# A change to a kernel

A Trainium2 kernel in raw Bass. Each change is traced through the code before it is run; then its result is given, and at the end why.

## The kernel

This version passes the check below. Parts that the changes do not touch are left out, as marked.

~~~python
import concourse.bass as bass
from concourse import mybir
from contextlib import ExitStack
F32 = mybir.dt.float32
I32 = mybir.dt.int32
BF16 = mybir.dt.bfloat16
ALU = mybir.AluOpType
ACT = mybir.ActivationFunctionType
AX = mybir.AxisListType.X
P = 128
B, S, D = 8, 256, 128
HALVES = S // P
ROW = S * D // P
# ... lines 14 to 26 left out
def row(b, n=ROW, at=0):
    return bass.ds(b * n + at, n if at == 0 else n)
def half(b, t):
    return bass.ds(b * ROW + t * D, D)
class Steps:
    def __init__(self, eng, sem, turn, per_turn):
        self.eng, self.sem, self.turn, self.per_turn, self.n = eng, sem, turn, per_turn, 0
# ... lines 34 to 39 left out
class Shared:
    def __init__(self, sem):
        self.sem, self.kept, self.turns = sem, {}, {}
    def take(self, stage, names, turns):
        if stage not in self.kept:
            self.kept[stage], self.turns[stage] = [self.sem(stage + "_" + n) for n in names], 0
        before = self.turns[stage]
        self.turns[stage] += turns
        return self.kept[stage], before
class Chip:
    pass
def allocate(nc, ctx):
    c = Chip()
    def sb(name, shape, dt=F32):
        return ctx.enter_context(nc.sbuf_tensor(name, shape, dt))
    c.X = sb("X", [P, B * ROW])
    c.Y = sb("Y", [P, B * ROW])
    c.ident = sb("ident", [P, P])
    c.identb = sb("identb", [P, P], BF16)
    c.causal = sb("causal", [P, P], BF16)
    c.bands = sb("bands", [P, 2 * P + WINDOW], BF16)
    c.shift = sb("shift", [P, P])
    c.carry = sb("carry", [P, P])
    c.headmask = sb("headmask", [P, P])
    c.headcol = sb("headcol", [P, NH])
    c.iota8 = sb("iota8", [P, HALVES, EXPERTS])
    c.neg_half = sb("neg_half", [P, 64])
    c.stats = sb("stats", [P, HALVES, 6])
    c.mv = sb("mv", [P, HALVES, 2])
    c.vareps = sb("vareps", [P, 32])
    c.rstd = sb("rstd", [P, 32])
    c.xn = sb("xn", [P, HALVES, D])
    c.xT = sb("xT", [P, S])
    c.next_row = sb("next_row", [P, HALVES, D])
    c.next_rowT = sb("next_rowT", [P, S])
# ... lines 75 to 81 stand in the diff
    c.probsT = sb("probsT", [P, 2, 512])
    c.recip = sb("recip", [P, 2, 32])
    c.ctx = sb("ctx", [P, HALVES, INNER])
    c.ctx2 = sb("ctx2", [P, HALVES, INNER])
    c.raw = sb("raw", [P, 4, 512])
    c.ctxT = sb("ctxT", [P, 8, S])
    c.wA = sb("wA", [P, 3 * INNER])
    c.wB = sb("wB", [P, 8 * D])
    c.wC = sb("wC", [P, 2 * FF])
    c.wD = sb("wD", [P, 3 * D])
    c.rope = sb("rope", [P, 4, HALVES, 2 * DH])
    c.ropes = sb("ropes", [P, 4, HALVES, DH])
    c.scl = sb("scl", [P, 4, DH])
    c.cols = sb("cols", [P, 32])
    c.colsA = sb("colsA", [P, 8 * DEPTH])
    c.rows = sb("rows", [P, 4, D])
    c.big = sb("big", [P, 2 * EXPERTS * 512])
    c.sq = sb("sq", [P, 2, 512])
    c.turnA = sb("turnA", [P, 2, 512])
    c.turnB = sb("turnB", [P, 2, 512])
    c.qk = sb("qk", [P, HALVES, 2, INNER])
    c.ss = sb("ss", [P, HALVES, 32])
    c.rs = sb("rs", [P, 3, HALVES, 32])
    c.v1 = sb("v1", [P, HALVES, D + 4])
    c.kvblock = sb("kvblock", [P, D + NH])
    c.hT = sb("hT", [P, 3, S])
    c.onehotT = sb("onehotT", [EXPERTS, S])
    c.bottom = sb("bottom", [EXPERTS, D])
    c.ints = sb("ints", [P, 64], I32)
    c.newton = sb("newton", [P, 3, 64])
    c.small = sb("small", [P, 16, HALVES * EXPERTS])
    c.bank = [ctx.enter_context(nc.psum_tensor(f"bank{i}", [P, 512], F32)) for i in range(8)]
    return c
def setup(nc, sem, c, io):
    loaded, zeroed, built = sem("x_loaded"), sem("consts_zeroed"), sem("consts_built")
    with nc.Block() as block:
        @block.sync
        def _(sp):
            for b in range(B):
                sp.dma_start(c.X[:, b * ROW:(b + 1) * ROW].rearrange("p (t d) -> p t d", t=HALVES),
                             io["x"][b].rearrange("(t p) d -> p t d", p=P)).then_inc(loaded, 16)
            sp.dma_start(c.headmask[:, :], io["headmask"]).then_inc(loaded, 16)
            sp.dma_start(c.headcol[:, :], io["headcol"]).then_inc(loaded, 16)
            sp.wait_ge(loaded, 16 * (B + 2))
# ... lines 126 to 132 stand in the diff
            v.memset(c.v1[:, :, :], 1.0)
            v.memset(c.hT[:, :, :], 1.0)
            last = v.memset(c.probsT[:, :, :], 0.0)
            last.then_inc(zeroed, 1)
        @block.gpsimd
        def _(pool):
            pool.wait_ge(zeroed, 1)
            def where(tile, n, keep, base, mult, step, fill):
                return pool.affine_select(out=tile, in_=tile, pattern=[[step, n]], compare_op=keep, fill=fill,
                                          base=base, channel_multiplier=mult)
            where(c.ident[:, :], P, ALU.not_equal, 0, 1, -1, 1.0)
            where(c.identb[:, :], P, ALU.not_equal, 0, 1, -1, 1.0)
            where(c.shift[:, :], P, ALU.not_equal, 1, 1, -1, 1.0)
            where(c.carry[:, :], P, ALU.not_equal, 1 - P, 1, -P, 1.0)
            where(c.causal[:, :], P, ALU.is_ge, 0, 1, -1, MASKED)
            first_half, second_half = c.bands[:, 0:P], c.bands[:, P:2 * P + WINDOW]
            where(first_half, P, ALU.is_ge, 0, 1, -1, MASKED)
            other = where(second_half, P + WINDOW, ALU.is_ge, WINDOW, 1, -1, MASKED)
            other.then_inc(built, 1)
            pool.wait_ge(built, 1)
            where(first_half, P, ALU.is_ge, WINDOW, -1, 1, MASKED)
            where(second_half, P + WINDOW, ALU.is_ge, 0, -1, 1, MASKED)
            pool.iota(c.small[:, 0, :].bitcast(I32), pattern=[[0, HALVES], [1, EXPERTS]], base=0,
                      channel_multiplier=0).then_inc(built, 1)
            pool.wait_ge(built, 2)
            pool.tensor_copy(c.iota8[:, :, :], c.small[:, 0, :].bitcast(I32).rearrange("p (t e) -> p t e", t=HALVES))
LN_STEPS = 2
class Norm:
    def __init__(self, c, src, gain=None, stage="norm", turns=B, bank=6):
        self.c, self.src, self.gain, self.bank = c, src, gain, c.bank[bank]
        names = ("var_ready", "rstd_ready", "xn_ready", "xT_in_psum", "xT_ready")
        (self.var_ready, self.rstd_ready, self.xn_ready, self.xT_in_psum,
         self.xT_ready), self.before = c.shared.take(stage, names, turns)
    def source(self, b, t):
        if self.src is None:
            return self.c.xn[:, t, :]
        return self.src[:, half(b, t)]
    def vector(self, v, b, step, turn=None):
        c, turn = self.c, (b if turn is None else turn) + self.before
# ... lines 172 to 180 left out
        for t in range(HALVES):
            last = v.tensor_scalar(c.xn[:, t, :], self.source(b, t), c.mv[:, t, 0:1], c.rstd[:, t:t + 1],
                                   ALU.subtract, ALU.mult)
        last.then_inc(self.xn_ready, 1)
    def pool(self, g, turn):
        c, turn = self.c, turn + self.before
        g.wait_ge(self.var_ready, turn + 1)
        g.tensor_tensor(c.rstd[:, 0:HALVES], c.vareps[:, 0:HALVES], c.neg_half[:, 0:HALVES],
# ... lines 189 to 192 left out
    def transpose(self, pe, turn):
        c, turn = self.c, turn + self.before
        pe.wait_ge(self.xn_ready, turn + 1)
        for t in range(HALVES):
            last = pe.transpose(self.bank[:, t * P:(t + 1) * P], c.xn[:, t, :], c.ident[:, :])
# ... lines 198 to 201 left out
        c, turn = self.c, turn + self.before
# ... lines 203 to 208 left out
class Core:
# ... lines 210 to 218 left out
        self.at, n = [], 0
# ... lines 220 to 225 left out
    def scores(self, pe, turn, h):
        c = self.c
        out = c.bank[h % 2]
        at = 0
        for t in range(HALVES):
            q, k = self.operands(h)
            first = self.blocks[t][0]
            k0 = first[0] * P + first[1]
# ... lines 234 to 246 left out
        for i, (t, kt, k0, kn, at) in enumerate(self.at):
# ... lines 248 to 266 left out
        turn = turn + self.before
# ... lines 268 to 279 left out
        c, H, turn = self.c, self.heads, turn + self.before
# ... lines 281 to 304 left out
    def normalise(self, v, turn, group):
# ... lines 306 to 311 left out
        for t in range(HALVES):
            dst = c.ctx[:, t, group * n * (w - 1):(group + 1) * n * (w - 1)].rearrange("p (h w) -> p h w", h=n)
            last = v.tensor_tensor(dst, src[:, t, :, 0:w - 1],
                                   rec[:, t, :].unsqueeze(2).broadcast_to((P, n, w - 1)), ALU.mult)
        last.then_inc(self.ctx_ready, 1)
    def scalar(self, a, turn):
        c, H, turn = self.c, self.heads, turn + self.before
# ... lines 319 to 331 left out
class NarrowHeads:
# ... lines 333 to 340 left out
        self.at = (0, self.span[0])
# ... lines 342 to 378 left out
        c, turn = self.c, turn + self.before
# ... lines 380 to 394 left out
    def pick_q(self, v, turn, h):
        c = self.c
        v.tensor_scalar(c.qT[:, 1 + h % 4, :], c.qT[:, 0, :], c.headcol[:, h:h + 1], None,
                        ALU.mult).then_inc(self.q_alone, 1)
    def vector(self, v, turn):
        c, turn = self.c, turn + self.before
# ... lines 401 to 415 left out
        for t in range(HALVES):
            last = v.tensor_copy(c.ctx[:, t, 0:D].rearrange("p (h d) -> p h d", h=NH),
                                 rec[:, t, :].unsqueeze(2).broadcast_to((P, NH, HD)))
# ... lines 419 to 421 left out
        v.tensor_tensor(c.ctxT[:, 0, :], c.bank[4][:, 0:S], c.ctxT[:, 1, :], ALU.mult).then_inc(self.ctxT_ready, 1)
# ... lines 423 to 431 left out
        c, turn = self.c, turn + self.before
# ... lines 433 to 513 left out
def add_rows(v, step, x, b, more, bias=None):
    first = v.tensor_tensor(x[:, row(b)], x[:, row(b)], more, ALU.add)
    if bias is None:
        return first
    step.after(first)
    halves = x[:, row(b)].rearrange("p (t d) -> p t d", t=HALVES)
    return v.tensor_tensor(halves, halves, bias.unsqueeze(1).broadcast_to((P, HALVES, D)), ALU.add)
NEWTON_STEPS = 11
def rsqrt(v, step, c, x, y, part=None):
    n = x.shape[-1]
    ints, a, b, y2 = c.ints[:, 0:n], c.newton[:, 0, 0:n], c.newton[:, 1, 0:n], c.newton[:, 2, 0:n]
    if part != 1:
        step.after(v.tensor_scalar(ints, x.bitcast(I32), 1, None, ALU.logical_shift_right))
        step.after(v.tensor_scalar(a.bitcast(I32), ints, -1.0, MAGIC, ALU.mult, ALU.add))
    newton = ((a, b), (b, a), (a, y))
    for src, dst in newton if part is None else (newton[0:1], newton[1:])[part]:
        step.after(v.tensor_tensor(y2, src, src, ALU.mult))
        step.after(v.scalar_tensor_tensor(out=y2, in0=y2, scalar=-0.5, in1=x, op0=ALU.mult, op1=ALU.mult))
        step.after(v.scalar_tensor_tensor(out=dst, in0=y2, scalar=1.5, in1=src, op0=ALU.add, op1=ALU.mult))
def experts(nc, sem, c, name, io, x, gated):
# ... lines 534 to 551 left out
    def over(col):
        return col.unsqueeze(2).broadcast_to((P, HALVES, EXPERTS))
    with nc.Block() as block:
# ... lines 555 to 620 left out
        def _(a):
            a.wait_ge(loaded, all_loaded)
            a.activation(c.cols[:, 30:31], c.neg_half[:, 0:1], ACT.Silu if gated else ACT.Relu)
# ... lines 624 to 643 left out
        def _(v):
            v.wait_ge(loaded, all_loaded)
            def hottest(step, src, top_k, dst):
                step.after(v.tensor_reduce(top_k, src, AX, ALU.max))
                step.after(v.tensor_tensor(equal, src, over(top_k), ALU.is_equal))
                step.after(v.scalar_tensor_tensor(out=cand, in0=equal, scalar=-float(EXPERTS), in1=c.iota8[:, :, :],
                                                  op0=ALU.mult, op1=ALU.add))
                step.after(v.tensor_reduce(top[:, 5, :], cand, AX, ALU.min))
                step.after(v.tensor_tensor(dst, cand, over(top[:, 5, :]), ALU.is_equal))
            with v.Fori(0, B) as b:
# ... lines 654 to 657 left out
                if gated:
                    step.after(v.tensor_copy(logits, psum))
                    hottest(step, logits, top[:, 0, :], best1)
                    step.after(v.scalar_tensor_tensor(out=rest, in0=best1, scalar=MASKED, in1=logits, op0=ALU.mult,
# ... lines 662 to 665 left out
                    step.after(v.tensor_scalar(top[:, 4, :], top[:, 3, :], 0.5, 0.5, ALU.mult, ALU.add))
                    step.after(v.tensor_scalar(top[:, 5, :], top[:, 3, :], -0.5, 0.5, ALU.mult, ALU.add))
                    step.after(v.tensor_tensor(weight, best1, over(top[:, 4, :]), ALU.mult))
                    step.after(v.tensor_tensor(tmp, best2, over(top[:, 5, :]), ALU.mult))
                    step.after(v.tensor_tensor(weight, weight, tmp, ALU.add))
                    share = weight
                else:
                    step.after(v.tensor_tensor(logits, psum, c.rows[:, 0, 0:EXPERTS].unsqueeze(1)
                                               .broadcast_to((P, HALVES, EXPERTS)), ALU.add))
# ... lines 675 to 680 left out
                def gather(e):
                    v.wait_ge(down_in_psum, b * EXPERTS + e + 1)
                    src = c.bank[4 + e % 2]
                    for t in range(HALVES):
                        part, acc = src[:, t * D:(t + 1) * D], c.ctx[:, t, 0:D]
                        if e == 0:
                            last = v.tensor_scalar(acc, part, share[:, t, e:e + 1], None, ALU.mult)
                        else:
                            last = v.scalar_tensor_tensor(out=acc, in0=part, scalar=share[:, t, e:e + 1], in1=acc,
                                                          op0=ALU.mult, op1=ALU.add)
                    last.then_inc(acc_done, 1)
                    v.wait_ge(acc_done, b * EXPERTS + e + 1)
                for e in range(EXPERTS):
                    if gated:
# ... lines 695 to 697 left out
                        v.tensor_tensor(hidden[:, e % 2, :], c.sq[:, e % 2, :], c.bank[2 * (e % 2) + 1][:, :],
                                        ALU.mult).then_inc(hidden_ready, 1)
# ... lines 700 to 702 left out
                halves = x[:, row(b)].rearrange("p (t d) -> p t d", t=HALVES)
                step.after(v.tensor_tensor(halves, halves, c.ctx[:, :, 0:D], ALU.add))
                if not gated:
                    v.wait_ge(bias_in_psum, b + 1)
                    step.after(v.tensor_tensor(x[:, row(b)], x[:, row(b)], c.bank[7][:, S:2 * S], ALU.add))
# ... lines 708 to 710 left out
def linear_attention(nc, sem, c, name, io, x):
# ... lines 712 to 724 left out
    with nc.Block() as block:
# ... lines 726 to 764 left out
        def _(a):
            a.activation(c.cols[:, 30:31], c.neg_half[:, 0:1], ACT.Exp)
# ... lines 767 to 774 left out
        def _(v):
            v.wait_ge(loaded, 64)
            with v.Fori(0, B) as b:
# ... lines 778 to 793 left out
                v.tensor_tensor(c.kvblock[:, 0:D], c.bank[3][:, 0:D], c.headmask[:, :], ALU.mult)
                v.tensor_scalar(c.kvblock[:, D:D + NH], c.headcol[:, :], c.bank[3][:, D:D + 1], None,
                                ALU.mult).then_inc(kv_ready, 1)
# ... lines 797 to 801 left out
                for t in range(HALVES):
                    last = v.tensor_tensor(c.ctx[:, t, 0:D].rearrange("p (h d) -> p h d", h=NH),
                                           num[:, t, 0:D].rearrange("p (h d) -> p h d", h=NH),
                                           den[:, t, :].unsqueeze(2).broadcast_to((P, NH, HD)), ALU.mult)
# ... lines 806 to 809 left out
def rotary_attention(nc, sem, c, name, io, x):
# ... lines 811 to 818 left out
    with nc.Block() as block:
# ... lines 820 to 844 left out
        def _(a):
            a.activation(c.cols[:, 30:31], c.neg_half[:, 0:1], ACT.Exp)
# ... lines 847 to 857 left out
        def _(v):
            v.wait_ge(loaded, 32)
            with v.Fori(0, B) as b:
# ... lines 861 to 874 left out
                halves = x[:, row(b)].rearrange("p (t d) -> p t d", t=HALVES)
                v.tensor_tensor(halves, halves, c.ctx[:, :, 0:D], ALU.add)
                step.end()
def rotate(v, src, straight, crossed, n, width, cos, sin):
# ... lines 879 to 881 left out
    def each(t):
        return t.unsqueeze(1).broadcast_to((P, n, t.shape[-1]))
    v.tensor_tensor(straight, src, each(cos), ALU.mult)
    v.tensor_tensor(crossed[:, :, 0:h], src[:, :, h:width], each(sin[:, 0:h]), ALU.mult)
    return v.tensor_tensor(crossed[:, :, h:width], src[:, :, 0:h], each(sin[:, h:width]), ALU.mult)
def latent_attention(nc, sem, c, name, io, x):
# ... lines 888 to 898 left out
    with nc.Block() as block:
# ... lines 900 to 936 left out
        def _(a):
            a.activation(c.cols[:, 30:31], c.neg_half[:, 0:1], ACT.Exp)
# ... lines 939 to 949 left out
        def _(v):
# ... lines 951 to 953 left out
            v.tensor_tensor(tiles[:, 8, :], c.bank[0][:, 3 * D:4 * D], c.headmask[:, :],
                            ALU.mult).then_inc(value_ready, 1)
            v.tensor_tensor(blocks[:, 0:3 * D].rearrange("p (n d) -> p n d", n=3),
                            c.bank[0][:, 0:3 * D].rearrange("p (n d) -> p n d", n=3),
                            c.headmask[:, :].unsqueeze(1).broadcast_to((P, 3, D)), ALU.mult)
            v.wait_ge(value_in_psum, 1)
            v.tensor_tensor(blocks[:, 3 * D:4 * D], c.bank[1][:, 0:D], c.headmask[:, :],
                            ALU.mult).then_inc(blocks_ready, 1)
            with v.Fori(0, B) as b:
# ... lines 963 to 970 left out
                step.after(v.tensor_scalar(ss, ss, 1.0 / HD, RMS_EPS, ALU.mult, ALU.add))
                rsqrt(v, step, c, ss, c.rs[:, 0, :, :].rearrange("p t h -> p (t h)"))
                for t in range(HALVES):
                    last = v.tensor_tensor(c.turnA[:, t, 0:2 * D].rearrange("p (h d) -> p h d", d=HD),
                                           c.bank[t][:, 0:2 * D].rearrange("p (h d) -> p h d", d=HD),
                                           c.rs[:, 0, t, :].unsqueeze(2).broadcast_to((P, 2 * NH, HD)), ALU.mult)
                step.after(last)
                for t in range(HALVES):
                    for which in range(2):
                        src = c.turnA[:, t, which * D:(which + 1) * D].rearrange("p (h d) -> p h d", d=HD)
                        dst = qk[:, t, 0] if which == 0 else src
                        last = v.tensor_tensor(dst, src, c.rows[:, 0, which * HD:(which + 1) * HD].unsqueeze(1)
                                               .broadcast_to((P, NH, HD)), ALU.mult)
# ... lines 984 to 993 left out
                v.tensor_tensor(x[:, row(b)], x[:, row(b)], c.bank[7][:, 0:S], ALU.add)
                step.end()
def norm_rows(nc, c):
    (var_ready, rstd_ready, step_v), before = c.shared.take("rows", ("var_ready", "rstd_ready", "steps"), B)
    with nc.Block() as block:
        @block.gpsimd
        def _(g):
            with g.Fori(0, B) as b:
                g.wait_ge(var_ready, before + b + 1)
                g.tensor_tensor(c.rstd[:, 0:HALVES], c.vareps[:, 0:HALVES], c.neg_half[:, 0:HALVES],
                                ALU.pow).then_inc(rstd_ready, 1)
        @block.vector
        def _(v):
            with v.Fori(0, B) as b:
                step = Steps(v, step_v, before + b, LN_STEPS)
                for t in range(HALVES):
                    last = v.bn_stats(c.stats[:, t, :], c.X[:, half(b, t)])
                step.after(last)
                v.memset(c.vareps[:, 30:31], 0.0)
                for t in range(HALVES):
                    last = v.bn_aggr(c.mv[:, t, :], c.stats[:, t, :])
                step.after(last)
                v.tensor_scalar(c.vareps[:, 0:HALVES], c.mv[:, :, 1], LN_EPS, None, ALU.add).then_inc(var_ready, 1)
                v.wait_ge(rstd_ready, before + b + 1)
                for t in range(HALVES):
                    v.tensor_scalar(c.Y[:, half(b, t)], c.X[:, half(b, t)], c.mv[:, t, 0:1], c.rstd[:, t:t + 1],
                                    ALU.subtract, ALU.mult)
                step.end()
def add_back(nc, c):
    with nc.Block() as block:
        @block.vector
        def _(v):
            v.tensor_tensor(c.X[:, :], c.X[:, :], c.Y[:, :], ALU.add)
QK_CHUNKS = 4
CHUNKS = 3 * INNER // 512
ROTATED = HALVES * QK_CHUNKS
CHUNK_ORDER = [(0, 0), (0, 4), (0, 1), (0, 2), (0, 5), (0, 3), (1, 0), (1, 4), (1, 1), (1, 2), (1, 5), (1, 3)]
QK_ORDER = [x for x in CHUNK_ORDER if x[1] < QK_CHUNKS]
PE_XT_SLOT, PE_CHUNK_SLOT = 0, 1
PE_CHUNK_SLOTS = {1 + j // 2: [j - j % 2, j - j % 2 + 1] for j in range(HALVES * CHUNKS)}
ACT_CHUNK_SLOTS = {1 + k: v for k, v in PE_CHUNK_SLOTS.items()}
DVE_ROTATE_SLOTS = {3: (0,), 4: (1, 2), 5: (3,), 6: (4,), 7: (5, 6), 8: (7,)}
DVE_RSQRT_SLOT = 9
PE_CTXT_SLOTS = {8: (0, 1), 9: (2, 3)}
COPY_CTXT_SLOTS = {9: (0, 1), 10: (2, 3)}
COPY_LAST_SLOT = 10
# ... lines 1040 to 1046 stand in the diff
SPAN = (P, P + WINDOW)
AT = (0, P)
FIRST_KEY = (0, P - WINDOW)
GROUPS_OF_2 = NH // 2
def windowed_transformers(nc, sem, c, name, io):
    w = io[name]
    names = ("attn_weights", "ff_weights", "tables_loaded", "tables_ready", "attn_added", "ff_added", "steps",
             "row_copied", "rowT_in_psum", "xT_ready", "chunk_in_psum", "chunk_copied", "chunk_squared",
             "straight_ready", "chunk_rotated", "sum_ready", "rs_ready", "first_half_scaled", "second_half_scaled", "qkT_in_psum",
             "qT_copied", "kT_copied", "scores_ready", "negmax_ready", "probs_ready", "probsT_in_psum",
             "probsT_ready", "ctx_in_psum", "recip_ready", "ctx_ready", "ctxT_in_psum", "ctxT_by_scalar",
             "ctxT_by_vector", "out_in_psum", "shifted_in_psum", "shifted_ready", "kept_ready", "ff_in_psum",
             "gelu_ready", "hidden_ready", "ff_out_in_psum", "ff_steps")
    s = Chip()
    (s.attn_weights, s.ff_weights, tables_loaded, s.tables_ready, s.attn_added, s.ff_added, s.steps,
     s.row_copied, s.rowT_in_psum, s.xT_ready, s.chunk_in_psum, s.chunk_copied, s.chunk_squared,
     s.straight_ready, s.chunk_rotated, s.sum_ready, s.rs_ready, s.first_half_scaled, s.second_half_scaled, s.qkT_in_psum,
     s.qT_copied, s.kT_copied, s.scores_ready, s.negmax_ready, s.probs_ready, s.probsT_in_psum,
     s.probsT_ready, s.ctx_in_psum, s.recip_ready, s.ctx_ready, s.ctxT_in_psum, s.ctxT_by_scalar,
     s.ctxT_by_vector, s.out_in_psum, s.shifted_in_psum, s.shifted_ready, s.kept_ready, s.ff_in_psum,
     s.gelu_ready, s.hidden_ready, s.ff_out_in_psum, ff_steps) = [sem(name + "_" + n) for n in names]
    ff_norm = Norm(c, None, (c.cols[:, 0:1], c.cols[:, 1:2]), "window_norm", 0, 4)
    wqkv, wo = c.wA[:, :], c.wB[:, :]
    w1, w2 = c.wC[:, :], c.wD[:, :]
    n_attn, n_ff = 16 * 3, 16 * 3
    vn, tn = HALVES * NH * (DH + 1), 8 * S
    V = (c.V, c.big[:, 0:vn].rearrange("p (t h e) -> p t h e", t=HALVES, h=NH))
    qT = (c.qT, c.big[:, vn:vn + tn].rearrange("p (k s) -> p k s", k=8))
    kT = (c.kT, c.big[:, vn + tn:vn + 2 * tn].rearrange("p (k s) -> p k s", k=8))
    ctx = (c.ctx, c.ctx2)
    at = vn + 2 * tn
    hT = (c.hT, c.big[:, at:at + 3 * S].rearrange("p (k s) -> p k s", k=3))
# ... lines 1079 to 1081 left out
    def scale(eng, t, w0, w1):
        n = (w1 - w0) * NH
        both = c.qk[:, t, w0:w1, :].rearrange("p w (h d) -> p (w h) d", d=DH)
        return eng.tensor_tensor(both, both, c.rs[:, 0, t, w0 * NH:w1 * NH].unsqueeze(2).broadcast_to((P, n, DH)),
                                 ALU.mult)
# ... lines 1087 to 1103 left out
        for (tq, tk, k0, kn, at, to) in blocks:
            last = pe.transpose(c.bank[2 + h % 2][0:kn, to:to + P], c.probs[:, h % 2, at:at + kn], c.ident[:, :])
        last.then_inc(s.probsT_in_psum, 1)
    def pe_weigh(pe, turn, j, h, first):
        group, w = h // 2, DH + 1
        pe.wait_ge(s.probsT_ready, turn * NH + h + 1)
        if h % 2 == 0 and not (first and group < 2):
            pe.wait_ge(s.ctx_ready, turn * GROUPS_OF_2 + group - 1)
        if h == 2 and first:
# ... lines 1113 to 1122 left out
    def pe_prepare(pe, q, slot, alone=False, start=False):
        if slot == PE_XT_SLOT:
            pe.wait_ge(s.row_copied, q + 1)
# ... lines 1126 to 1130 left out
            for t in range(HALVES):
                last = pe.transpose(c.bank[6][:, t * P:(t + 1) * P], c.next_row[:, t, :], c.ident[:, :])
            last.then_inc(s.rowT_in_psum, 1)
        for i in PE_CHUNK_SLOTS.get(slot, ()):
# ... lines 1135 to 1141 left out
        for i in PE_QKT_SLOTS.get(slot, ()):
# ... lines 1143 to 1157 left out
    def pe_finish(pe, turn, j, slot, alone=False):
        for i in PE_CTXT_SLOTS.get(slot, ()):
# ... lines 1160 to 1169 left out
                                        ctx[j][:, t, at:at + P], c.ident[:, :])
            last.then_inc(s.ctxT_in_psum, 1)
        if slot == PE_OUT_SLOT:
            pe.wait_ge(s.ctxT_by_scalar, (turn + 1) * 2)
            pe.wait_ge(s.ctxT_by_vector, (turn + 1) * 2)
            for t in range(HALVES):
                for k in range(8):
                    last = pe.matmul(c.bank[7][:, t * D:(t + 1) * D], c.ctxT[:, k, t * P:(t + 1) * P],
                                     wo[:, k * D:(k + 1) * D], start=(k == 0), stop=(k == 7))
            last.then_inc(s.out_in_psum, 1)
    def pe_window(pe, turn, j, first=False, last=False):
        for h in range(NH):
            pe_turn_probs(pe, turn, h)
            if h + 2 < NH:
                pe_scores(pe, turn, j, h + 2)
            elif not last:
                pe_scores(pe, turn + 1, 1 - j, h + 2 - NH)
            if h >= 1:
                pe_weigh(pe, turn, j, h - 1, first)
            elif not first:
                pe_weigh(pe, turn - 1, 1 - j, NH - 1, False)
            if not first:
                pe_finish(pe, turn - 1, 1 - j, h, last)
            if not last:
                pe_prepare(pe, turn + 1, h, False, first)
        if last:
            pe_weigh(pe, turn, j, NH - 1, False)
            pe_shift(pe, turn - (B - 1), 0)
            for slot in range(NH):
                pe_finish(pe, turn, j, slot, True)
            ff_norm.transpose(pe, turn - (B - 1))
# ... lines 1201 to 1208 stand in the diff
                g.wait_ge(s.chunk_copied, q * len(CHUNK_ORDER) + CHUNK_ORDER.index((t, k)) + 1)
                if m >= 2:
                    g.wait_ge(s.sum_ready, q * ROTATED + m - 1)
                cos = c.ropes[:, 2 * (k // 2), t, :].unsqueeze(1).broadcast_to((P, 8, DH))
                g.tensor_tensor(c.turnA[:, m % 2, :].rearrange("p (h d) -> p h d", h=8),
                                c.raw[:, m % 4, :].rearrange("p (h d) -> p h d", h=8), cos,
                                ALU.mult).then_inc(s.straight_ready, 1)
            if m >= 1:
                t, k = QK_ORDER[m - 1]
                g.wait_ge(s.straight_ready, q * ROTATED + m)
                g.wait_ge(s.chunk_rotated, q * ROTATED + m)
                g.tensor_tensor(c.qk[:, t, k // 2, (k % 2) * 512:(k % 2) * 512 + 512], c.turnA[:, (m - 1) % 2, :],
                                c.turnB[:, (m - 1) % 2, :], ALU.add).then_inc(s.sum_ready, 1)
        if slot == POOL_SCALE_SLOT:
            g.wait_ge(s.rs_ready, q + 1)
            g.wait_ge(s.sum_ready, (q + 1) * ROTATED)
            scale(g, 0, 0, 2).then_inc(s.first_half_scaled, 1)
    def act_probs(a, turn, h):
        a.wait_ge(s.negmax_ready, turn * NH + h + 1)
        for t in range(HALVES):
            last = a.activation(c.probs[:, h % 2, AT[t]:AT[t] + SPAN[t]], c.bank[h % 2][:, AT[t]:AT[t] + SPAN[t]],
                                ACT.Exp, bias=c.negmax[:, h, t:t + 1])
        last.then_inc(s.probs_ready, 1)
    def act_copy_probs(a, turn, h):
        a.wait_ge(s.probsT_in_psum, turn * NH + h + 1)
        k0, kn, to = blocks[2][2:4] + blocks[2][5:6]
        a.activation(c.probsT[:, h % 2, 0:2 * P], c.bank[2 + h % 2][:, 0:2 * P], ACT.Identity)
        a.activation(c.probsT[k0:k0 + kn, h % 2, to:to + P], c.bank[2 + h % 2][0:kn, to:to + P],
                     ACT.Identity).then_inc(s.probsT_ready, 1)
    def act_copy_chunks(a, q, j, slot):
        for i in ACT_CHUNK_SLOTS.get(slot, ()):
# ... lines 1240 to 1252 left out
    def act_prepare(a, q, j, slot):
        hi = D // 2
        if slot == PE_XT_SLOT:
            a.wait_ge(s.rowT_in_psum, q + 1)
            a.activation(c.next_rowT[0:hi, :], c.bank[6][0:hi, 0:S], ACT.Identity)
            a.activation(c.next_rowT[hi:D, 0:1], c.bank[6][hi:D, 0:1], ACT.Copy, scale=0.0)
            a.activation(c.next_rowT[hi:D, 1:S], c.bank[6][hi:D, 0:S - 1], ACT.Identity).then_inc(s.xT_ready, 1)
        for i in COPY_QKT_SLOTS.get(slot, ()):
# ... lines 1261 to 1263 left out
    def act_finish(a, turn, slot):
        for i in COPY_CTXT_SLOTS.get(slot, ()):
# ... lines 1266 to 1268 left out
    def act_window(a, turn, j, first=False, last=False):
        for h in range(NH):
# ... lines 1271 to 1277 left out
            if not first:
# ... lines 1279 to 1292 left out
    def dve_normalise(v, turn, j, group):
# ... lines 1294 to 1300 left out
        v.tensor_tensor(dst, src[:, :, 0:DH].rearrange("p (t h) d -> p t h d", t=HALVES),
                        rec.rearrange("p (t h) -> p t h", t=HALVES).unsqueeze(3).broadcast_to((P, HALVES, 2, DH)),
                        ALU.mult).then_inc(s.ctx_ready, 1)
    def dve_prepare(v, step, q, j, slot):
        ss, rs = c.ss[:, :, :].rearrange("p t h -> p (t h)"), c.rs[:, 0, :, :].rearrange("p t h -> p (t h)")
        for m in DVE_ROTATE_SLOTS.get(slot, ()):
# ... lines 1307 to 1315 left out
            for to, frm in ((0, h2), (h2, 0)):
                last = v.tensor_tensor(out[:, :, to:to + h2], src[:, :, frm:frm + h2],
                                       sin[:, to:to + h2].unsqueeze(1).broadcast_to((P, 8, h2)), ALU.mult)
# ... lines 1319 to 1330 left out
        for i in COPY_QKT_SLOTS.get(slot, ()):
            if i % 2 == 1:
                v.wait_ge(s.qkT_in_psum, q * 8 + i + 1)
                v.tensor_copy(part_of(kT[j], i // 2), c.bank[7][:, :]).then_inc(s.kT_copied, 1)
    def dve_finish(v, turn, b, slot):
        for i in COPY_CTXT_SLOTS.get(slot, ()):
            if i % 2 == 1:
                v.wait_ge(s.ctxT_in_psum, turn * 4 + i + 1)
                v.tensor_copy(part_of(c.ctxT, i), c.bank[6][:, :]).then_inc(s.ctxT_by_vector, 1)
        if slot == DVE_OUT_SLOT:
            v.wait_ge(s.out_in_psum, turn + 1)
            v.tensor_tensor(c.Y[:, row(b)], c.Y[:, row(b)], c.bank[7][:, 0:S], ALU.add).then_inc(s.attn_added, 1)
    def dve_steps(v, q):
        return Steps(v, s.steps, q, 1 + NEWTON_STEPS)
    def dve_window(v, turn, b, j, first=False, last=False):
        step = None if last else dve_steps(v, turn + 1)
        for h in range(NH):
            if h + 1 < NH:
                dve_negmax(v, turn, h + 1)
            elif not last:
                dve_negmax(v, turn + 1, 0)
            if h % 2 == 1 and h >= 3:
                dve_normalise(v, turn, j, (h - 3) // 2)
            elif h == 1 and not first:
                dve_normalise(v, turn - 1, 1 - j, GROUPS_OF_2 - 1)
            if not first:
                dve_finish(v, turn - 1, b - 1, h)
            if not last:
                dve_prepare(v, step, turn + 1, 1 - j, h)
        if last:
            dve_normalise(v, turn, j, GROUPS_OF_2 - 1)
            for slot in range(NH):
                dve_finish(v, turn, b, slot)
                if slot == COPY_LAST_SLOT:
# ... lines 1365 to 1370 stand in the diff
        for t in range(HALVES):
            last = pe.matmul(c.bank[3][:, t * hi:(t + 1) * hi], c.shift[:, :],
                             c.Y[:, bass.ds(b * ROW + t * D + hi, hi)], start=True, stop=(t == 0))
            if t == 1:
                last = pe.matmul(c.bank[3][:, t * hi:(t + 1) * hi], c.carry[:, :],
                                 c.Y[:, bass.ds(b * ROW + hi, hi)], start=False, stop=True)
        last.then_inc(s.shifted_in_psum, 1)
    def pe_ff_out(pe, turn, j):
        pe.wait_ge(s.hidden_ready, (turn + 1) * 3)
        pe.wait_ge(s.ff_added, FF_FROM + turn)
        for t in range(HALVES):
            for k, (at, n) in enumerate(FF_CHUNKS):
                m = n + (k == 2)
# ... lines 1384 to 1390 stand in the diff
        for k, (at, n) in enumerate(FF_CHUNKS):
            if not first:
                pe.wait_ge(s.hidden_ready, turn * 3 + k - 2)
            for side in range(2):
# ... lines 1395 to 1417 stand in the diff
            a.wait_ge(s.ff_in_psum, turn * 3 + k + 1)
# ... lines 1419 to 1426 stand in the diff
        v.wait_ge(s.kept_ready, turn + 1)
        ff_norm.vector(v, b, step, turn)
        step.end()
# ... lines 1430 to 1436 stand in the diff
            v.wait_ge(s.gelu_ready, turn * 3 + k + 1)
            v.scalar_tensor_tensor(out=hT[j][0:n, k, :], in0=c.bank[k][0:n, 0:S],
# ... lines 1439 to 1446 stand in the diff
            @block.sync
            def _(sp):
                sp.dma_start(c.rope[:, :, :, 0:DH], w["rope"]).then_inc(tables_loaded, 16)
                with sp.Fori(layer0, layer1) as d:
                    sp.wait_ge(s.attn_added, ATTN_FROM + d * B - 1)
                    sp.dma_start(wqkv, w["wqkv"][bass.ds(d, 1)].rearrange("a p n -> (a p) n")).then_inc(s.attn_weights, 16)
                    sp.dma_start(c.scl[:, :, :].rearrange("p a b -> p (a b)"),
                                 w["scales"][bass.ds(d, 1)].rearrange("a n -> (a n)").partition_broadcast(P)).then_inc(s.attn_weights, 16)
                    sp.wait_ge(s.attn_added, ATTN_FROM + d * B)
                    sp.dma_start(wo, w["wo"][bass.ds(d, 1)].rearrange("a p n -> (a p) n")).then_inc(s.attn_weights, 16)
                    sp.wait_ge(s.ff_added, FF_FROM + d * B)
                    sp.dma_start(w1, w["w1"][bass.ds(d, 1)].rearrange("a p n -> (a p) n")).then_inc(s.ff_weights, 16)
                    sp.dma_start(w2, w["w2"][bass.ds(d, 1)].rearrange("a p n -> (a p) n")).then_inc(s.ff_weights, 16)
                    sp.dma_start(c.cols[:, 0:8], w["cols"][bass.ds(d, 1)].rearrange("a p n -> (a p) n")).then_inc(s.ff_weights, 16)
                sp.wait_ge(s.attn_weights, n_attn * layer1)
                sp.wait_ge(s.ff_weights, n_ff * layer1)
            @block.tensor
            def _(pe):
                def layer(d, last):
                    turn = d * B
                    pe_scores(pe, turn, 0, 0)
                    pe_scores(pe, turn, 0, 1)
                    pe_window(pe, turn, 0, first=True)
                    with pe.Fori(0, B // 2 - 1) as pair:
                        pe_window(pe, turn + pair * 2 + 1, 1)
                        pe_window(pe, turn + pair * 2 + 2, 0)
# ... lines 1473 to 1481 stand in the diff
                        if slot == PE_CHUNK_SLOT:
                            pe.wait_ge(s.attn_weights, weights)
                        pe_prepare(pe, turn, slot, True, True)
                prepare(layer0 * B, range(NH), (layer0 + 1) * n_attn)
                with pe.Fori(layer0, layer1 - 1) as d:
                    layer(d, False)
                layer(layer1 - 1, True)
            @block.gpsimd
            def _(g):
                def prepare(d, slots):
                    for slot in slots:
                        if slot == PE_XT_SLOT:
                            g.wait_ge(s.tables_ready, d + 1)
                        pool_prepare(g, d * B, 0, slot)
                def layer(d, last):
                    with g.Fori(1, B) as b:
                        for slot in range(NH):
                            pool_prepare(g, d * B + b, b, slot)
                    pool_ff(g, d * B, 0)
# ... lines 1501 to 1508 stand in the diff
                layer(layer1 - 1, True)
            @block.scalar
            def _(a):
                def prepare(turn, slots):
                    for slot in slots:
                        act_copy_chunks(a, turn, 0, slot)
                        act_prepare(a, turn, 0, slot)
                def layer(d, last):
                    turn = d * B
                    a.activation(c.cols[:, 30:31], c.neg_half[:, 0:1], ACT.Exp)
                    act_probs(a, turn, 0)
                    act_window(a, turn, 0, first=True)
                    with a.Fori(0, B // 2 - 1) as pair:
                        act_window(a, turn + pair * 2 + 1, 1)
                        act_window(a, turn + pair * 2 + 2, 0)
                    a.wait_ge(s.ff_weights, d * n_ff + n_ff)
# ... lines 1525 to 1533 stand in the diff
                layer(layer1 - 1, True)
            @block.vector
            def _(v):
                if number == 0:
                    v.sem_inc(s.attn_added, ATTN_FROM)
                    v.sem_inc(s.ff_added, FF_FROM)
                v.wait_ge(tables_loaded, 16 * (number + 1))
                v.memset(c.recip[:, 0, 31:32], 0.0)
                v.memset(V[1][:, :, :, :], 1.0)
                v.memset(hT[1][:, :, :], 1.0)
                def tables(d):
                    v.wait_ge(s.attn_weights, (d + 1) * n_attn)
                    v.tensor_tensor(c.ropes[:, :, :, :], c.rope[:, :, :, 0:DH],
                                    c.scl[:, :, :].unsqueeze(2).broadcast_to((P, 4, HALVES, DH)),
                                    ALU.mult).then_inc(s.tables_ready, 1)
                    v.wait_ge(s.tables_ready, d + 1)
                def prepare(d, step, slots):
                    for slot in slots:
                        if slot == PE_XT_SLOT:
                            tables(d)
                        dve_prepare(v, step, d * B, 0, slot)
                def layer(d, last):
                    turn = d * B
                    dve_negmax(v, turn, 0)
                    dve_window(v, turn, 0, 0, first=True)
                    with v.Fori(0, B // 2 - 1) as pair:
                        dve_window(v, turn + pair * 2 + 1, pair * 2 + 1, 1)
                        dve_window(v, turn + pair * 2 + 2, pair * 2 + 2, 0)
                    dve_window(v, turn + B - 1, B - 1, 1, last=True)
# ... lines 1563 to 1571 stand in the diff
                step = dve_steps(v, layer0 * B)
                prepare(layer0, step, range(NH))
                step.end()
                with v.Fori(layer0, layer1 - 1) as d:
                    layer(d, False)
                layer(layer1 - 1, True)
    return run
def store(nc, sem, c, io):
    stored = sem("stored")
    with nc.Block() as block:
        @block.sync
        def _(sp):
            for b in range(B):
                sp.dma_start(io["out"][b].rearrange("(t p) d -> p t d", p=P),
                             c.X[:, b * ROW:(b + 1) * ROW].rearrange("p (t d) -> p t d", t=HALVES)).then_inc(stored, 16)
            sp.wait_ge(stored, 16 * B)
STOP = 99
def program(nc, io):
    with ExitStack() as ctx:
        c = allocate(nc, ctx)
        def sem(name):
            return ctx.enter_context(nc.semaphore(name))
        c.shared = Shared(sem)
        setup(nc, sem, c, io)
        transformer = windowed_transformers(nc, sem, c, "wt", io)
        def layer_on_Y(body):
            norm_rows(nc, c)
            body()
            add_back(nc, c)
        def last_block():
            plain_attention(nc, sem, c, "a3", io, c.Y, False, True)
            experts(nc, sem, c, "e3", io, c.Y, False)
# ... lines 1604 to 1613 left out
        for part in parts[:STOP]:
            part()
# ... lines 1616 to 1667 left out
        for k, (at, n) in enumerate(FF_CHUNKS):
# ... lines 1669 to 1714 left out
~~~

## The check

Each version is built for the chip and then run in the instruction-level simulator with its race detector on. The run must end, and the outputs must be finite and agree with the reference within bounds. A version can fail by a data race, a semaphore race, a deadlock, NaN or inf, wrong values, a read of memory that it has not written, or a refusal by the build. The simulator fills memory that was never written with NaN and refuses most reads of bytes that still belong to an earlier tile. The race detector takes semaphore waits and drains, with what follows from them, as order. Queue order serves between TensorE's matmuls and transposes, except in the row-tile case below; on another engine it does not order a compute instruction's write after an earlier compute instruction's read, whatever the distance. It also counts as data races, when nothing orders them, two engines on one PSUM bank and 32-partition quadrant, reads included; two matmuls from different row tiles of one tiling mode into one bank and quadrant; and two Pool instructions in which different Q7 cores both read or both write the same 16 partitions, the cores being counted from each operand's start partition. A wait on an engine's compute instruction covers its earlier compute instructions. Most reads of SBUF or PSUM bytes last written under another tensor's name are refused, padding included.

## Change 1, to the kernel above

~~~diff
--- before.py
+++ after.py
@@ -75,7 +75,7 @@
     c.qT = sb("qT", [P, 8, S])
     c.kT = sb("kT", [P, 8, S])
     c.V = sb("V", [P, HALVES, NH, DH + 1])
-    c.spare = sb("spare", [P, 1])
+    c.one = sb("one", [P, 1])
     c.sums = sb("sums", [P, HALVES, NH])
     c.negmax = sb("negmax", [P, NH, HALVES])
     c.probs = sb("probs", [P, 2, 512])
@@ -126,7 +126,7 @@
         @block.vector
         def _(v):
             for tile, value in ((c.ident, 0.0), (c.identb, 0.0), (c.causal, 0.0), (c.bands, 0.0),
-                                (c.shift, 0.0), (c.carry, 0.0), (c.neg_half, -0.5)):
+                                (c.shift, 0.0), (c.carry, 0.0), (c.one, 1.0), (c.neg_half, -0.5)):
                 last = v.memset(tile[:, :], value)
             v.memset(c.V[:, :, :, :], 1.0)
             v.memset(c.xT[:, :], 0.0)
@@ -1040,7 +1040,7 @@
 PE_OUT_SLOT, DVE_OUT_SLOT = 11, 12
 PE_QKT_SLOTS = {12: (0, 1), 13: (2, 3), 14: (4, 5), 15: (6, 7)}
 COPY_QKT_SLOTS = {12: (0,), 13: (1, 2), 14: (3, 4), 15: (5, 6, 7)}
-PREPARE_IN_FF = {2: (0, 1, 2), 3: (3, 4, 5), 4: (6, 7, 8), 5: (9, 10, 11), 6: (12, 13), 7: (14, 15)}
+PREPARE_IN_FF = {2: ((0,), (1,)), 3: ((2,), (3,)), 4: ((4,), (5,)), 5: ((6,), (7, 8)), 6: ((9, 10), (11,)), 7: ((12, 13), (14, 15))}
 POOL_ROTATE_SLOTS = {2: (0,), 3: (1, 2), 4: (3,), 5: (4,), 6: (5, 6), 7: (7,), 8: (8,)}
 POOL_SCALE_SLOT = 10
 ATTN_FROM, FF_FROM = 2, B
@@ -1201,8 +1201,8 @@
     def pool_prepare(g, q, b, slot):
         if slot == PE_XT_SLOT:
             g.wait_ge(s.ff_added, FF_FROM + q - B + 1)
-            g.memset(c.spare[:, 0:1], 0.0)
-            g.tensor_copy(c.next_row[:, :, :].rearrange("p t d -> p (t d)"), c.Y[:, row(b)]).then_inc(s.row_copied, 1)
+            g.tensor_tensor(c.next_row[:, :, :].rearrange("p t d -> p (t d)"), c.Y[:, row(b)],
+                            c.one[:, 0:1].broadcast_to((P, ROW)), ALU.mult).then_inc(s.row_copied, 1)
         for m in POOL_ROTATE_SLOTS.get(slot, ()):
             if m < ROTATED:
                 t, k = QK_ORDER[m]
@@ -1365,6 +1365,8 @@
                     dve_ff_norm(v, turn - (B - 1), 0)
         else:
             step.end()
+    def beside_ff(step, part):
+        return PREPARE_IN_FF[step][part] if step in PREPARE_IN_FF else ()
     def pe_shift(pe, turn, b):
         pe.wait_ge(s.attn_added, ATTN_FROM + turn + 1)
         hi = D // 2
@@ -1384,7 +1386,7 @@
                 last = pe.matmul(c.bank[5][:, t * D:(t + 1) * D], hT[j][0:m, k, t * P:(t + 1) * P],
                                  w2[0:m, k * D:(k + 1) * D], start=(k == 0), stop=(k == 2))
         last.then_inc(s.ff_out_in_psum, 1)
-    def pe_ff_step(pe, turn, b, j, first=False, last=False):
+    def pe_ff_step(pe, turn, b, j, first, last, beside):
         if not last:
             pe_shift(pe, turn + 1, b + 1)
         ff_norm.wait_transposed(pe, turn)
@@ -1395,23 +1397,25 @@
                 done = pe.matmul(c.bank[k][0:n, side * S:(side + 1) * S],
                                  w1[:, side * FF + at:side * FF + at + n], c.xT[:, :], start=True, stop=True)
             done.then_inc(s.ff_in_psum, 1)
+        beside(b, 0)
         if not first:
             pe_ff_out(pe, turn - 1, 1 - j)
         if not last:
             ff_norm.transpose(pe, turn + 1)
+        beside(b, 1)
     def pool_ff(g, turn, b):
         g.wait_ge(s.shifted_in_psum, turn + 1)
-        g.memset(c.spare[:, 0:1], 0.0)
         hi = D // 2
-        g.tensor_copy(c.xn[:, :, 0:hi],
-                      c.Y[:, row(b)].rearrange("p (t d) -> p t d", t=HALVES)[:, :, 0:hi]).then_inc(s.kept_ready, 1)
+        kept = c.Y[:, row(b)].rearrange("p (t d) -> p t d", t=HALVES)[:, :, 0:hi]
+        one = c.one[:, 0:1].unsqueeze(1).broadcast_to((P, HALVES, hi))
+        g.tensor_tensor(c.xn[:, :, 0:hi], kept, one, ALU.mult).then_inc(s.kept_ready, 1)
         ff_norm.pool(g, turn)
     def act_shifted(a, turn):
         hi = D // 2
         a.wait_ge(s.shifted_in_psum, turn + 1)
         a.activation(c.xn[:, :, hi:D], c.bank[3][:, 0:D].rearrange("p (t d) -> p t d", t=HALVES),
                      ACT.Identity).then_inc(s.shifted_ready, 1)
-    def act_ff_step(a, turn, last=False):
+    def act_ff_step(a, turn, b, last, beside):
         if not last:
             act_shifted(a, turn + 1)
         for k, (at, n) in enumerate(FF_CHUNKS):
@@ -1419,8 +1423,10 @@
             a.activation(c.probs[0:n, :, :].rearrange("p a b -> p (a b)")[:, k * S:(k + 1) * S],
                          c.bank[k][0:n, S:2 * S], ACT.Gelu,
                          bias=c.cols[0:n, 5 + k:6 + k]).then_inc(s.gelu_ready, 1)
+        beside(b, 0)
         if not last:
             ff_norm.scalar(a, turn + 1)
+        beside(b, 1)
     def dve_ff_norm(v, turn, b):
         step = Steps(v, ff_steps, turn, LN_STEPS)
         v.wait_ge(s.shifted_ready, turn + 1)
@@ -1430,7 +1436,7 @@
     def dve_ff_add(v, turn, b):
         v.wait_ge(s.ff_out_in_psum, turn + 1)
         v.tensor_tensor(c.Y[:, row(b)], c.Y[:, row(b)], c.bank[5][:, 0:S], ALU.add).then_inc(s.ff_added, 1)
-    def dve_ff_step(v, turn, b, j, first=False, last=False):
+    def dve_ff_step(v, turn, b, j, first, last, beside):
         if not last:
             dve_ff_norm(v, turn + 1, b + 1)
         for k, (at, n) in enumerate(FF_CHUNKS):
@@ -1439,8 +1445,10 @@
                                    scalar=c.cols[0:n, 2 + k:3 + k],
                                    in1=c.probs[0:n, :, :].rearrange("p a b -> p (a b)")[:, k * S:(k + 1) * S],
                                    op0=ALU.add, op1=ALU.mult).then_inc(s.hidden_ready, 1)
+        beside(b, 0)
         if not first:
             dve_ff_add(v, turn - 1, b - 1)
+        beside(b, 1)
     def run(number):
         layer0, layer1 = number * DEPTH, (number + 1) * DEPTH
         with nc.Block() as block:
@@ -1473,9 +1481,8 @@
                     pe_window(pe, turn + B - 1, 1, last=True)
                     pe.wait_ge(s.ff_weights, d * n_ff + n_ff)
                     for b in range(B):
-                        pe_ff_step(pe, turn + b, b, b % 2, first=(b == 0), last=(b == B - 1))
-                        if not last:
-                            prepare(turn + B, PREPARE_IN_FF.get(b, ()), (d + 2) * n_attn)
+                        pe_ff_step(pe, turn + b, b, b % 2, b == 0, b == B - 1, lambda step, part: last or prepare(
+                            turn + B, beside_ff(step, part), (d + 2) * n_attn))
                     pe_ff_out(pe, turn + B - 1, 1)
                 def prepare(turn, slots, weights):
                     for slot in slots:
@@ -1501,8 +1508,8 @@
                     for b in range(B):
                         if b + 1 < B:
                             pool_ff(g, d * B + b + 1, b + 1)
-                        if not last:
-                            prepare(d + 1, PREPARE_IN_FF.get(b, ()))
+                        for part in range(0 if last else 2):
+                            prepare(d + 1, beside_ff(b, part))
                 prepare(layer0, range(NH))
                 with g.Fori(layer0, layer1 - 1) as d:
                     layer(d, False)
@@ -1525,9 +1532,8 @@
                     act_window(a, turn + B - 1, 1, last=True)
                     a.activation(c.cols[:, 30:31], c.neg_half[:, 0:1], ACT.Gelu)
                     for b in range(B):
-                        act_ff_step(a, turn + b, last=(b == B - 1))
-                        if not last:
-                            prepare(turn + B, PREPARE_IN_FF.get(b, ()))
+                        act_ff_step(a, turn + b, b, b == B - 1, lambda step, part: last or prepare(
+                            turn + B, beside_ff(step, part)))
                 prepare(layer0 * B, range(NH))
                 with a.Fori(layer0, layer1 - 1) as d:
                     layer(d, False)
@@ -1563,9 +1569,8 @@
                     v.wait_ge(s.ff_weights, d * n_ff + n_ff)
                     step = None if last else dve_steps(v, turn + B)
                     for b in range(B):
-                        dve_ff_step(v, turn + b, b, b % 2, first=(b == 0), last=(b == B - 1))
-                        if not last:
-                            prepare(d + 1, step, PREPARE_IN_FF.get(b, ()))
+                        dve_ff_step(v, turn + b, b, b % 2, b == 0, b == B - 1, lambda at, part: last or prepare(
+                            d + 1, step, beside_ff(at, part)))
                     dve_ff_add(v, turn + B - 1, B - 1)
                     if not last:
                         step.end()
~~~

### Trace

1. Diff inventory.
   - `c.spare` becomes `c.one` `[P, 1]`, set to 1.0 in setup by Vector.
   - `PREPARE_IN_FF` now gives two parts per step: 2: 0 | 1; 3: 2 | 3; 4: 4 | 5; 5: 6 | 7,8; 6: 9,10 | 11; 7: 12,13 | 14,15.
   - `pool_prepare` slot 0 drops the memset; its copy becomes a multiply by `c.one` into `c.next_row`, with `row_copied`.
   - `beside_ff` is new. `pe_ff_step`, `act_ff_step` and `dve_ff_step` call `beside(b, 0)` after their chunk loops and `beside(b, 1)` at their end.
   - `pool_ff` drops the memset and multiplies into `c.xn[:, :, 0:hi]`, with `kept_ready`.
   - The four `layer` bodies pass lambdas, or on Pool loop over the two parts.

2. `c.one`: does anything write it before Pool reads it? `(c.one, 1.0)` stands in the Vector memset loop of setup. The later `last.then_inc(zeroed, 1)` covers it, and Pool does `pool.wait_ge(zeroed, 1)` in the same setup. The size is 4 bytes per partition, as before. Closed.

3. Are the new Pool operands legal? `c.one[:, 0:1].broadcast_to((P, ROW))` is [128, 256] with step 0, against `c.Y[:, row(b)]` of 256 columns. In `pool_ff`, `[P,1]` becomes `[P,1,1]` and then `(128, 2, 64)`, which matches `kept` and the output. All are SBUF and fp32, start at partition 0, and keep each Q7 core on its own 16 partitions. Multiplying by 1.0 does not change the values.

4. Do the removed memsets take an order with them? Neither carried a wait or an increment. `g.wait_ge(s.ff_added, ...)` and `g.wait_ge(s.shifted_in_psum, turn + 1)` remain and now stand directly before the multiplies. For `c.xn`, PE issues `pe_shift(turn+1)` after the transpose of turn's `xn`, and that increment covers the earlier transpose. No order is lost.

5. Do the lambdas bind the right names? `last` and `turn` come from `layer`. On Vector the parameters are `at, part`, so `step` stays the `dve_steps` object. In the last layer `last or ...` returns without preparing. Steps 0 and 1 yield `()`. Slots 0 to 15 each appear once, in rising order.

6. Slot 0 at step 2, for layer d+1 with q = (d+1)B. Pool waits for `tables_ready`, which Vector gives in `beside(2, 0)`, and for `ff_added` ≥ B + dB + 1, which Vector reaches at step 1 through `dve_ff_add` of batch 0. Vector gets to `beside(2, 0)` after the hidden chunks of step 2. Those need PE's `ff_in_psum` and Scalar's Gelu, both issued before their own `beside(2, 0)`. No cycle here.

7. Between part 0 and part 1, PE runs `pe_ff_out(turn - 1)` and `ff_norm.transpose(turn + 1)`. `pe_ff_out(turn - 1)` needs `ff_added` of the turn before it, which Vector gave one step earlier. Scalar runs `ff_norm.scalar(turn + 1)` after that transpose. Vector runs `dve_ff_add(turn - 1)` after PE's ff_out. None of these depends on part 1 of another engine, so the split inside a step is harmless there.

8. Now the boundaries between steps. Can an engine in slot n need another engine's slot n+1? The rotation tables differ:
   - Pool: `POOL_ROTATE_SLOTS = {2: (0,), 3: (1, 2), 4: (3,), 5: (4,), 6: (5, 6), ...}`
   - Vector: `DVE_ROTATE_SLOTS = {3: (0,), 4: (1, 2), 5: (3,), 6: (4,), 7: (5, 6), ...}`

   For each m ≥ 1 Pool does `g.wait_ge(s.chunk_rotated, q * ROTATED + m)`. The threshold base of ROTATED per turn means one Vector increment per m; the line that increments is left out.
   - Pool slot 3, m = 1: needs count 1, from Vector m = 0 in slot 3.
   - Pool slot 3, m = 2: needs count 2, from Vector m = 1 in slot 4.
   - Pool slot 4, m = 3: needs 3, from Vector m = 2 in slot 4.
   - Pool slot 5, m = 4: needs 4, from Vector slot 5.
   - Pool slot 6, m = 5: needs 5, from Vector m = 4 in slot 6; m = 6 needs 6, from Vector m = 5 in slot 7.

   So Pool's slot 3 leans on Vector's slot 4, and its slot 6 on Vector's slot 7.

9. In the old grouping, 3: (3, 4, 5) and 4: (6, 7, 8), both pairs lay within one step. In the new one, slot 3 is part 1 of step 3 and slot 4 is part 0 of step 4.

   Pool's program is: step 3: `pool_ff` of batch 4, slot 2, slot 3; step 4: `pool_ff` of batch 5, slot 4.

   Vector's program is: step 3: `dve_ff_norm(turn + 4)`, hidden chunks, slot 2, `dve_ff_add`, slot 3 (m = 0); step 4: `dve_ff_norm(turn + 5)`, hidden chunks, slot 4 (m = 1, 2), where `turn` is the layer base dB.

10. Does Vector's step 4 need Pool's step 4 before slot 4? `dve_ff_norm` contains `v.wait_ge(s.kept_ready, turn + 1)`, with base + 5 as its turn, so it needs base + 6. The only printed increment of `kept_ready` is the multiply in `pool_ff`, once per batch. After batches 0 to 4 it is base + 5. The sixth comes from Pool's step 4, behind slot 3 in Pool's stream.

11. The cycle: Pool is stopped in slot 3, m = 2, at `chunk_rotated` ≥ 8q + 2 while the value is 8q + 1. Vector is stopped at `kept_ready` ≥ base + 6 while the value is base + 5. Each holds what the other needs. Does an unseen line give Vector's m = 1 earlier? Its slot loop is `for m in DVE_ROTATE_SLOTS.get(slot, ())`, and slot 3 holds only 0. The wait does not depend on timing.

12. Is this path executed? The opening `prepare(layer0, range(NH))` has no FF work between slots, and the windows have none on Pool, so they survive. `layer(d, False)` inside `Fori(layer0, layer1 - 1)` runs when DEPTH exceeds 1. The value of DEPTH is left out, but the kernel name has d4 and the loop exists for it.

13. The remaining pair: slot 6 is part 0 and slot 7 is part 1 of step 5. Vector does only `dve_ff_add` between them, which waits on PE's ff_out of the previous turn and not on Pool. PE at that point waits for nothing from Pool's slot 6. That pair would pass.

14. Ranking. No race or illegal operand appears in the printed changes. The circular wait between Pool slot 3 and Vector's norm for batch 5 arises on every schedule in the first non-final layer. The forecast is a hang at FF steps 3 to 4, before any output is stored.

Verdict before the run: it deadlocks (chance of passing: 4 in 100).

### Result

The version deadlocked.

~~~text
DeadlockException: Deadlock detected!
simulate(): machine quiescent with 13 timeline(s) still parked — deadlock:
  Core 0: DVE waits for PL, PL waits for DVE.
  The program has branches, so an instruction said to be still to come may never run.
  Core 0: DVE is stuck at I-8620 (BNStats, kernel.py:173): wt_kept_ready (Sem139) is 5 and must be >= 6. PL I-5069 (TensorTensor, kernel.py:1411) adds 1 on each pass of its loop, and PL is stuck in that loop at I-5133; 31 more instructions would add to it.
  Core 0: PL is stuck at I-5133 (TensorTensor, kernel.py:1220): wt_chunk_rotated (Sem117) is 65 and must be >= 66. DVE I-7479 (TensorTensor, kernel.py:1317) adds 1 on each pass of its loop, and DVE is stuck in that loop at I-8620; 119 more instructions would add to it.
  Core 
~~~

## Trying a fix

Step 11 found it: with q = 8, Pool waits for wt_chunk_rotated 66 at 65, and Vector for wt_kept_ready 6 at 5. The regrouped PREPARE_IN_FF caused it. Slots 3 and 4 must share a step, and 6 and 7 must stay together. The message is cut.

~~~diff
--- before.py
+++ after.py
@@ -1041,5 +1041,5 @@
 PE_QKT_SLOTS = {12: (0, 1), 13: (2, 3), 14: (4, 5), 15: (6, 7)}
 COPY_QKT_SLOTS = {12: (0,), 13: (1, 2), 14: (3, 4), 15: (5, 6, 7)}
-PREPARE_IN_FF = {2: ((0,), (1,)), 3: ((2,), (3,)), 4: ((4,), (5,)), 5: ((6,), (7, 8)), 6: ((9, 10), (11,)), 7: ((12, 13), (14, 15))}
+PREPARE_IN_FF = {2: ((0,), (1,)), 3: ((2,), (3, 4)), 4: ((), (5,)), 5: ((6,), (7, 8)), 6: ((9, 10), (11,)), 7: ((12, 13), (14, 15))}
 POOL_ROTATE_SLOTS = {2: (0,), 3: (1, 2), 4: (3,), 5: (4,), 6: (5, 6), 7: (7,), 8: (8,)}
 POOL_SCALE_SLOT = 10
~~~

Vector now reaches m = 1 and 2 in step 3 before its norm for batch 5, so Pool can finish slot 3 and give the sixth kept_ready. All sixteen slots still appear once, in order. Slots 6 and 7 straddle two parts of step 5, but Vector's addition between them needs only PE's previous output. The risk is a left-out wait in the chunk copies or around rs_ready that crosses a part or step boundary. Chance of passing: 87 in 100.

The patched version passed the check.

The run confirms that the regrouping ends the deadlock; the patched version was not run on a chip. It cures the fault and adds no wait. It gives up one piece of the split: slot 4 joins slot 3, and part 0 of step 4 is empty. "must share a step" holds only for the unchanged rotation tables: moving Pool's m = 2 to slot 4 in `POOL_ROTATE_SLOTS` would also remove the wait in slot 3 on Vector's slot 4. For slots 6 and 7, "together" can mean only one step, since they stay in separate parts.

## Why change 1 failed

A semaphore wait is satisfiable only if the increment that it needs does not stand behind a wait on the waiting engine's own later work. This follows from the code's waits and each engine's program order. The old `3: (3, 4, 5)` protected these lines by keeping slots 3 and 4 in one step, with no norm between them.

The Trainium skill's page on debugging hangs lists unsatisfiable semaphore waits as a cause, so a chip would hang too (not run).

The trace in hindsight. The forecast before the run was right, and steps 8 to 11 decided it. Steps 8 and 11 rested on a left-out line for the increment of `chunk_rotated`; the message shows an instruction that adds 1 on each pass of its loop, and the value 65 = 8 * 8 + 1 after Vector's m = 0 fits one increment per m. Step 12 guessed DEPTH from the name; the hang shows that the path is executed. Step 13's claim that the pair of slots 6 and 7 would pass is borne out, since the patched version leaves that pair as change 1 placed it. The patched version keeps the `c.one` multiplies and the removed memsets and passes, which supports steps 2 to 5 in the simulator.

To carry over. When prepared work is split into smaller parts between other steps of several in-order engines, compare the slot tables of the engines: a wait in slot n that only another engine's slot n+1 satisfies can close a cycle once a cross-engine wait stands between the slots.
